# Tail of the GNN layer: residual add by accumulating DMA, stores moved to the sync queue, a separate output buffer for the last node step, earlier statistics for the first node steps

A Trainium2 kernel in raw Bass, reviewed for correctness before it was run.

## The reference

~~~python
import numpy as np
import jax
import jax.numpy as jnp
def _softmax(x, axis=-1):
    return jax.nn.softmax(x, axis=axis)
def _gelu(x):
    return jax.nn.gelu(x, approximate=True)
def _silu(x):
    return jax.nn.silu(x)
def _sigmoid(x):
    return jax.nn.sigmoid(x)
def _layernorm(x, axis=-1, eps=1e-05):
    m = jnp.mean(x, axis=axis, keepdims=True)
    v = jnp.var(x, axis=axis, keepdims=True)
    return (x - m) / jnp.sqrt(v + eps)
def _scatter_add(tgt, idx, src, axis=0):
    return tgt.at[idx].add(src)
def _segment_sum(src, seg, n):
    return jax.ops.segment_sum(src, seg, n)
kernel_name = 'mk_gnn_preln_d1_gnn_r32_b36566'
def setup_inputs(seed: int=0):
    np.random.seed(seed)
    _w = jnp.asarray
    def _rec_inputs():
        import jax
        import jax.numpy as jnp
        _gk = jax.random.key(seed)
        x = -0.000202 + 1 * jax.random.normal(jax.random.fold_in(_gk, 1), (50000, 128), jnp.float32)
        src = jax.random.randint(jax.random.fold_in(_gk, 2), (25000,), 0, 50000, jnp.int32)
        dst = jax.random.randint(jax.random.fold_in(_gk, 3), (25000,), 0, 50000, jnp.int32)
        _o = jnp.argsort(dst, stable=True)
        src = src[_o]
        dst = dst[_o]
        edge_attr_32 = 0.000279952 + 1.00013 * jax.random.normal(jax.random.fold_in(_gk, 11), (25000, 32), jnp.float32)
        node_vec = jax.random.uniform(jax.random.fold_in(_gk, 13), (50000,), jnp.float32, 0.0, 0.999884)
        return (x, src, dst, edge_attr_32, node_vec)
    x, src, dst, edge_attr_32, node_vec = _rec_inputs()
    def _L0_gnn_setup():
        import jax, jax.numpy as jnp
        import numpy as np
        N_NODES = 50000
        N_EDGES = 20000
        HIDDEN = 128
        EDGE_DIM = 32
        def _init_linear(key, fan_in, fan_out):
            kw, kb = jax.random.split(key)
            bound = 1.0 / np.sqrt(fan_in)
            W = jax.random.uniform(kw, (fan_in, fan_out), jnp.float32, -bound, bound)
            b = jax.random.uniform(kb, (fan_out,), jnp.float32, -bound, bound)
            return (W, b)
        def _layernorm(x, gamma, beta, eps=1e-05):
            mu = jnp.mean(x, axis=-1, keepdims=True)
            var = jnp.mean(jnp.square(x - mu), axis=-1, keepdims=True)
            return (x - mu) * jax.lax.rsqrt(var + eps) * gamma + beta
        key = jax.random.key(seed)
        ks = jax.random.split(key, 10)
        node_features = jax.random.normal(ks[0], (N_NODES, HIDDEN), jnp.float32)
        edge_index = jax.random.randint(ks[1], (2, N_EDGES), 0, N_NODES, jnp.int64)
        edge_features = jax.random.normal(ks[2], (N_EDGES, EDGE_DIM), jnp.float32)
        coordination = jax.random.uniform(ks[3], (N_NODES,), jnp.float32)
        msg_in = 2 * HIDDEN + EDGE_DIM + 2
        upd_in = 2 * HIDDEN + 1
        mW1, mb1 = _init_linear(ks[4], msg_in, HIDDEN)
        mW2, mb2 = _init_linear(ks[5], HIDDEN, HIDDEN)
        uW1, ub1 = _init_linear(ks[6], upd_in, HIDDEN)
        uW2, ub2 = _init_linear(ks[7], HIDDEN, HIDDEN)
        ln_gamma = jnp.ones((HIDDEN,), jnp.float32)
        ln_beta = jnp.zeros((HIDDEN,), jnp.float32)
        return {'node_features': node_features, 'edge_index': edge_index, 'edge_features': edge_features, 'coordination': coordination, 'mW1': mW1, 'mb1': mb1, 'mW2': mW2, 'mb2': mb2, 'uW1': uW1, 'ub1': ub1, 'uW2': uW2, 'ub2': ub2, 'ln_gamma': ln_gamma, 'ln_beta': ln_beta}
    _L0_gnn_all = _L0_gnn_setup()
    _L0_gnn_in = {k: v for k, v in _L0_gnn_all.items() if k in ('mW1', 'mb1', 'mW2', 'mb2', 'uW1', 'ub1', 'uW2', 'ub2', 'ln_gamma', 'ln_beta')}
    del _L0_gnn_all
    return {'x': x, 'src': src, 'dst': dst, 'edge_attr_32': edge_attr_32, 'node_vec': node_vec, 'L0_gnn_mW1': _L0_gnn_in['mW1'], 'L0_gnn_mb1': _L0_gnn_in['mb1'], 'L0_gnn_mW2': _L0_gnn_in['mW2'], 'L0_gnn_mb2': _L0_gnn_in['mb2'], 'L0_gnn_uW1': _L0_gnn_in['uW1'], 'L0_gnn_ub1': _L0_gnn_in['ub1'], 'L0_gnn_uW2': _L0_gnn_in['uW2'], 'L0_gnn_ub2': _L0_gnn_in['ub2'], 'L0_gnn_ln_gamma': _L0_gnn_in['ln_gamma'], 'L0_gnn_ln_beta': _L0_gnn_in['ln_beta']}
def reference(x, src, dst, edge_attr_32, node_vec, L0_gnn_mW1, L0_gnn_mb1, L0_gnn_mW2, L0_gnn_mb2, L0_gnn_uW1, L0_gnn_ub1, L0_gnn_uW2, L0_gnn_ub2, L0_gnn_ln_gamma, L0_gnn_ln_beta):
    import jax
    import jax.numpy as jnp
    def _L0_gnn_ref(node_features, edge_index, edge_features, coordination, mW1, mb1, mW2, mb2, uW1, ub1, uW2, ub2, ln_gamma, ln_beta):
        import jax, jax.numpy as jnp
        import numpy as np
        N_NODES = 50000
        N_EDGES = 20000
        HIDDEN = 128
        EDGE_DIM = 32
        def _init_linear(key, fan_in, fan_out):
            kw, kb = jax.random.split(key)
            bound = 1.0 / np.sqrt(fan_in)
            W = jax.random.uniform(kw, (fan_in, fan_out), jnp.float32, -bound, bound)
            b = jax.random.uniform(kb, (fan_out,), jnp.float32, -bound, bound)
            return (W, b)
        def _layernorm(x, gamma, beta, eps=1e-05):
            mu = jnp.mean(x, axis=-1, keepdims=True)
            var = jnp.mean(jnp.square(x - mu), axis=-1, keepdims=True)
            return (x - mu) * jax.lax.rsqrt(var + eps) * gamma + beta
        n_nodes = node_features.shape[0]
        src, dst = (edge_index[0], edge_index[1])
        edge_input = jnp.concatenate([node_features[src], node_features[dst], edge_features, coordination[src][:, None], coordination[dst][:, None]], axis=-1)
        h = jax.nn.silu(edge_input @ mW1 + mb1)
        messages = h @ mW2 + mb2
        aggregated = jax.ops.segment_sum(messages, dst, num_segments=n_nodes)
        update_input = jnp.concatenate([node_features, aggregated, coordination[:, None]], axis=-1)
        u = jax.nn.silu(update_input @ uW1 + ub1)
        upd = u @ uW2 + ub2
        return _layernorm(node_features + upd, ln_gamma, ln_beta)
    edge_index = jnp.stack([src, dst])
    h = jnp.maximum(_layernorm(x, axis=-1), 0.0)
    x = x + _L0_gnn_ref(h, edge_index, edge_attr_32, node_vec, L0_gnn_mW1, L0_gnn_mb1, L0_gnn_mW2, L0_gnn_mb2, L0_gnn_uW1, L0_gnn_ub1, L0_gnn_uW2, L0_gnn_ub2, L0_gnn_ln_gamma, L0_gnn_ln_beta)
    return x
_drawn_inputs = setup_inputs
def setup_inputs(seed=0):
    import zlib
    import numpy as np
    out = dict(_drawn_inputs(seed))
    spreads = {'L0_gnn_ln_gamma': (1.0, 0.2), 'L0_gnn_ln_beta': (0.0, 0.1)}
    factors = {'edge_attr_32': 8.0,
     'node_vec': 8.0,
     'L0_gnn_mW1': 5.093,
     'L0_gnn_mb1': 34.836,
     'L0_gnn_mW2': 4.941,
     'L0_gnn_mb2': 51.506,
     'L0_gnn_ub1': 6.929}
    for name, (base, spread) in spreads.items():
        noise = np.random.default_rng([zlib.crc32(name.encode()), seed]).standard_normal(out[name].shape)
        drawn = base * np.exp(spread * noise) if base else spread * noise
        out[name] = jnp.asarray(drawn.astype(out[name].dtype))
    for name, factor in factors.items():
        out[name] = (out[name] * factor).astype(out[name].dtype)
    return out
~~~

## The kernel before

This version passed the check below.

Parts that the change does not touch are left out, as marked.

~~~python
from contextlib import ExitStack
from itertools import count
import concourse.bass as bass
from concourse import mybir
P = 128
H = 128
EDGE_DIM = 32
NODES = 50000
EDGES = 25000
EPS = 1e-5
E_TILES = 4
E_STEP = E_TILES * P
EDGE_STEPS = -(-EDGES // E_STEP)
EDGES_PAD = EDGE_STEPS * E_STEP
EDGE_PAIRS = -(-EDGE_STEPS // 2)
EDGE_COLS = EDGES_PAD // P
N_TILES = 8
N_STEP = N_TILES * P
NODE_STEPS = -(-NODES // N_STEP)
NODES_PAD = NODE_STEPS * N_STEP
NODE_BLOCKS = NODE_STEPS * N_TILES
ROW = H + 1
FEAT = EDGE_DIM + 2
COORDS = 2 * E_TILES
MSG_ROW = H + 1
WINDOW = 112
SEARCH = 256
PER_LANE = 4
LANES = NODE_BLOCKS // PER_LANE
LANE_EDGES = PER_LANE * E_STEP // N_TILES
SEEN = LANE_EDGES + 2 * SEARCH
MSG_ROWS = EDGES_PAD + P
NO_NODE = NODES_PAD + N_STEP
TABLE_STEPS = -(-(NO_NODE + 1 + P) // N_STEP)
TABLE_ROWS = TABLE_STEPS * N_STEP
DUMMY = TABLE_ROWS - P
EARLY_WINDOWS = (E_STEP - WINDOW - SEARCH) // (LANE_EDGES // PER_LANE) + 1
RING = 4
EARLY_TILES = 3
NODE_LAG = 4
N_APART = 3
BEFORE_FLAG = 1
MAGIC = 0x5F3759DF
ROOT_SCALE, ROOT_A, ROOT_B = 0.7233932484367724, (-3.0692141, 2.756387), (-0.65370209, 0.8934843)
C_IDENT, C_LOWER = 0, P
C_BOUND = 2 * P
C_SEARCH = C_BOUND + PER_LANE + 1
C_BASE = C_SEARCH + PER_LANE + 1
C_DUMMY = C_BASE + NODE_BLOCKS
C_COLS = C_DUMMY + 1
WHOLE, EDGES_ONLY, NODES_ONLY = "whole", "edges", "nodes"
def wait(eng, semaphore, count):
    if isinstance(count, int) and count <= 0:
        return
# ... lines 55 to 69 left out
class Iteration:
# ... lines 71 to 81 left out
    def edge(self, shift):
        return self._step(shift, EDGE_STEPS, self.edges)
    def node(self, shift):
        return self._step(shift - self.lag, NODE_STEPS, self.nodes)
    def edges_upto(self, shift):
# ... lines 87 to 101 left out
    def scaled_apart(self):
# ... lines 103 to 105 left out
        return range(N_TILES // 2 if done.n == NODE_STEPS - 1 else 0, N_TILES)
    def added_apart(self):
        done = self.node(-2)
        return bool(self.scaled_apart()) and done.n < NODE_STEPS - 1
    def stats_before(self):
        return self.n + (EDGE_STEPS - 1 if self.mode == NODES_ONLY else 0)
PIPELINES = {WHOLE: (11, 47, NODE_STEPS + NODE_LAG + 2),
# ... lines 113 to 123 left out
def gnn_layer(nc, rows, x_steps, ends, dst_all, dst_seen, attr, node_vec, mW1, mb1, mW2, mb2, uW1, ub1, uW2, ub2,
              gamma, beta, consts, iota_row, out):
    f32, bf16, i32 = mybir.dt.float32, mybir.dt.bfloat16, mybir.dt.int32
    ALU, ACT, AX = mybir.AluOpType, mybir.ActivationFunctionType, mybir.AxisListType
# ... lines 128 to 132 left out
    msgs = nc.dram_tensor("msgs", (MSG_ROWS, MSG_ROW), f32, kind="Internal").ap()
    msgs_v = msgs[0:EDGES_PAD, :].rearrange("(s p t) f -> s p t f", p=P, t=E_TILES)
    first_dram = nc.dram_tensor("first_dram", (LANES, PER_LANE), i32, kind="Internal").ap()
    table = nc.dram_tensor("table", (TABLE_ROWS, H), f32, kind="Internal").ap()
# ... lines 137 to 139 left out
    with ctx:
        def sb(name, shape, dt=f32):
            return ctx.enter_context(nc.sbuf_tensor(name, shape, dt))
        def pb(name, shape, dt=f32):
            return ctx.enter_context(nc.psum_tensor(name, shape, dt))
        def sem(name):
            return ctx.enter_context(nc.semaphore(name))
# ... lines 147 to 187 left out
        NS = 3 * N_TILES
# ... lines 189 to 222 left out
        msg_loaded = [[sem(f"msg_loaded{b}{h}") for h in range(2)] for b in range(2)]
        stored = [sem(f"stored{b}") for b in range(2)]
        dst_copied, ends_norm_ready = sem("dst_copied"), sem("ends_norm_ready")
        ends_transposed, ends_copied = sem("ends_transposed"), sem("ends_copied")
        hidden_e_summed, hidden_e_ready = sem("hidden_e_summed"), sem("hidden_e_ready")
        msg_summed, msg_ready = sem("msg_summed"), sem("msg_ready")
        x_beta_ready, x_norm_ready = sem("x_beta_ready"), sem("x_norm_ready")
        x_transposed, x_copied = sem("x_transposed"), sem("x_copied")
        match_ready, iota_loaded = sem("match_ready"), sem("iota_loaded")
        hidden_n_summed, hidden_n_ready = sem("hidden_n_summed"), sem("hidden_n_ready")
        update_summed, centred_ready, out_ready = sem("update_summed"), sem("centred_ready"), sem("out_ready")
        half_out, scaled, added = sem("half_out"), sem("scaled"), sem("added")
        ends_stats, x_stats, y_stats = sem("ends_stats"), sem("x_stats"), sem("y_stats")
        stat_ops, rstd_ready = sem("stat_ops"), sem("rstd_ready")
        table_cleared, lone_loaded, lone_equal_ready = sem("table_cleared"), sem("lone_loaded"), sem("lone_equal_ready")
        lone_repeats_ready, lone_row_ready = sem("lone_repeats_ready"), sem("lone_row_ready")
        lone_summed, lone_sums_ready, lone_scattered = sem("lone_summed"), sem("lone_sums_ready"), sem("lone_scattered")
        no_messages = sem("no_messages")
        agg_loaded = [sem(f"agg_loaded{b}") for b in range(2)]
        block = ctx.enter_context(nc.Block())
        def load_flag(eng):
            eng.wait_ge(flag_known, 1)
            return eng.value_load(sorted_near[0:1, 0:1], min_val=0, max_val=1)
        N_FOLD, N_WEIGHTS, N_LATE = 6, 5, 2
        def run_steps(eng, body, scatter=None, after_first=None):
            for n in range(BEFORE_FLAG):
                body(Iteration(EDGES_ONLY, n, 0))
            if after_first:
                after_first()
            flag = load_flag(eng)
            with eng.If(flag > 0):
                run_pipeline(eng, WHOLE, body, BEFORE_FLAG)
            with eng.Else():
# ... lines 256 to 260 left out
        def _(sp):
# ... lines 262 to 268 left out
            def load_attr(s):
                b = s.slot
                wait_apart(sp, hidden_e_summed, s.n - RING + 2, sp_passed)
                if isinstance(s.n, int) and s.n == 0:
                    sp.wait_ge(feat_cleared, 1 + RING // 2)
                sp.dma_start(feat_t[b // 2][0:EDGE_DIM, :, :].rearrange("f s e -> f (s e)"), attr_v[s.pair()]).then_inc(attr_loaded[b // 2], 16)
# ... lines 275 to 277 left out
                wait_apart(sp, hidden_e_summed, s.n - RING + 1, sp_passed)
                for side in range(2):
                    sp.dma_start(feat_t[b // 2][EDGE_DIM + side:EDGE_DIM + side + 1, b % 2, :].rearrange("o (t p) -> o t p", p=P),
                                 coords[b][side * E_TILES:(side + 1) * E_TILES, :]).then_inc(coords_moved[b], 16)
            def load_nodes(k):
                b = k.slot
                wait_apart(sp, x_norm_ready, k.n - RING + 1, sp_passed)
                wait_apart(sp, x_beta_ready, k.n - RING + 1, sp_passed)
                sp.dma_start(x_in[b][:, :, :], x_v[k.n]).then_inc(x_loaded[b], 16)
            def store_last(k):
                wait_apart(sp, out_ready, k.n + 2 - N_APART, sp_passed)
                tail = slice(N_TILES // 2, N_TILES)
                sp.dma_start(out_v[k.n][:, tail, :], y_out[k.half][:, tail, :]).then_inc(stored[k.half], 16)
            def body(it):
                soon, k, done, e, own = it.node(1), it.node(0), it.node(-2), it.edge(-2), it.edge(-1)
                def load_ahead():
                    if further := it.node(5):
                        if it.begins_nodes():
                            for n in range(further.n):
                                load_nodes(Step(n, n, 0))
                        load_nodes(further)
                def load_pairs():
                    if (s := it.edge(2)) and s.slot % 2 == 0:
                        load_edges(s)
                    if (s := it.edge(0)) and s.slot % 2 == 0:
                        load_attr(s)
                def store_messages():
# ... lines 305 to 324 left out
                def load_windows(firsts, windows):
# ... lines 326 to 336 left out
                    if windows.start == 0:
                        return
                    if isinstance(soon.n, int) and soon.n == 0:
                        sp.wait_ge(lone_scattered, 16 * EDGE_COLS)
                    sp.dma_start(agg_in[soon.half][:, :, :], table_v[soon.n]).then_inc(agg_loaded[soon.half], 16)
                soonest, rest = range(EARLY_WINDOWS), range(EARLY_WINDOWS, N_TILES)
                if not k:
# ... lines 344 to 349 left out
                    store_messages()
                    load_row()
                    load_windows(firsts, rest)
                else:
                    firsts = find_windows()
                    load_windows(firsts, soonest)
                    if own:
                        move_coords(own)
                    store_messages()
                    load_row()
                    load_windows(firsts, rest)
                    load_pairs()
                if done and not it.node(-1):
                    sp.wait_ge(half_out, 1)
                    sp.dma_start(out_v[done.n][:, 0:N_TILES // 2, :], y_out[done.half][:, 0:N_TILES // 2, :]).then_inc(stored[done.half], 16)
                    store_last(done)
            def scatter():
                sp.wait_ge(first_loaded, 16)
                sp.wait_ge(tail_cleared, 16)
                for b in range(RING):
                    sp.wait_ge(msg_stored[b], 16 * len(range(b, EDGE_STEPS, RING)))
                with sp.Fori(0, TABLE_STEPS) as s:
                    sp.dma_start(table_clear[s], zeros[:, :, :]).then_inc(table_cleared, 16)
                with sp.Fori(0, EDGE_COLS) as i:
                    sp.wait_ge(lone_scattered, 16 * i)
                    sp.dma_start(lone_msg[:, :], msgs[bass.ds(P * i, P), :]).then_inc(lone_loaded, 16)
                    sp.dma_start(lone_own[:, :], dst_all.rearrange("(i p o) -> i p o", p=P, o=1)[i]).then_inc(lone_loaded, 16)
# ... lines 377 to 390 left out
            sp.dma_start(first_edge[:, :], first_dram.rearrange("(o a) b -> o (a b)", o=1)).then_inc(first_loaded, 16)
            run_steps(sp, body, scatter)
            for b in range(2):
                sp.wait_ge(stored[b], 16 * ((NODE_STEPS + 1 - b) // 2 + (b == (NODE_STEPS - 1) % 2)))
        @block.gpsimd
        def _(pool):
            nc.gpsimd.memset(zeros[:, :, :], 0.0).then_inc(zeros_made, 1)
            def gather(s, t, side, dst):
                nc.gpsimd.indirect_dma_start(
                    out=dst, out_offset=None, in_=rows,
                    in_offset=bass.IndirectOffsetOnAxis(ap=end_idx[s.slot // 2][:, s.slot % 2, t, side:side + 1], axis=0),
                ).then_inc(gathered[s.slot], 16)
            def add_apart(it):
                done = it.node(-2)
                pool.wait_ge(x_beta_ready, done.n + 1)
                for half in range(2):
                    pool.wait_ge(scaled, 2 * (done.n - (NODE_STEPS - N_APART)) + half + 1)
                    tiles = slice(half * N_TILES // 2, (half + 1) * N_TILES // 2)
                    nc.gpsimd.tensor_tensor(y_out[done.half][:, tiles, :], y_out[done.half][:, tiles, :], x_beta[done.slot][:, tiles, :],
                                            ALU.add).then_inc(added, 1)
            def body(it):
                new = it.edge(0)
                if it.added_apart():
                    add_apart(it)
                if new:
                    wait_apart(pool, edge_loaded[new.slot // 2], (new.fills4 + 1) * 16, pool_passed)
                    wait_apart(pool, ends_norm_ready, new.n - RING + 1, pool_passed)
                    wait_apart(pool, coords_turned, new.n - RING + 1, pool_passed)
                    for t in range(E_TILES):
                        gather(new, t, 0, ends_in[new.slot][:, 0, t, :])
                        gather(new, t, 1, ends_in[new.slot][:, 1, t, :])
            def scatter():
                pool.wait_ge(table_cleared, 16 * TABLE_STEPS)
                with pool.Fori(0, EDGE_COLS) as i:
                    wait_apart(pool, lone_row_ready, i + 1, pool_passed)
                    wait_apart(pool, lone_sums_ready, i + 1, pool_passed)
                    nc.gpsimd.indirect_dma_start(
                        out=table, out_offset=bass.IndirectOffsetOnAxis(ap=lone_row[:, 0:1], axis=0),
                        in_=lone_sums[:, :], in_offset=None, compute_op=ALU.add,
                    ).then_inc(lone_scattered, 16)
            run_steps(pool, body, scatter)
        @block.tensor
        def _(pe):
# ... lines 434 to 452 left out
            def body(it):
                near, k, own, e = it.node(1), it.node(0), it.edge(-1), it.edge(-2)
                def begin_messages():
                    if not e:
                        return
                    pe.wait_ge(ends_copied, e.n + 1)
                    wait(pe, msg_ready, e.n)
                    nc.tensor.matmul(ps_e[:, :], w_src[:, :], ends_t[:, 0:E_STEP], start=True, stop=False)
                    nc.tensor.matmul(ps_e[:, :], w_dst[:, :], ends_t[:, E_STEP:], start=False, stop=False)
# ... lines 462 to 464 left out
                def turn_coords():
                    if not own:
                        return
                    pe.wait_ge(gathered[own.slot], (own.fills4 + 1) * 32 * E_TILES)
                    wait(pe, coords_copied, own.n)
                    nc.tensor.transpose(ps_f[0:COORDS, 0:P], ends_in[own.slot][:, :, :, H].rearrange("p s t -> p (s t)"), ident).then_inc(coords_turned, 1)
                def turn_nodes(edges_copied):
                    if not near:
                        return
                    pe.wait_ge(x_norm_ready, near.n + 1)
                    wait(pe, x_copied, near.n)
                    if not it.turns_first():
                        wait(pe, ends_copied, edges_copied)
                    turned = ps_upd if it.turns_first() else ps_t
                    for j in range(N_TILES):
                        last = nc.tensor.transpose(turned[:, cols(j)], x_norm[near.half][:, j, :], ident)
                    last.then_inc(x_transposed, 1)
                def end_messages():
                    if not e:
# ... lines 484 to 491 left out
                def turn_ends(nodes_copied):
                    if not own:
                        return
                    pe.wait_ge(ends_norm_ready, own.n + 1)
                    wait(pe, ends_copied, own.n)
                    wait(pe, x_copied, nodes_copied)
                    for t in range(2 * E_TILES):
                        last = nc.tensor.transpose(ps_t[:, cols(t)], ends_norm[own.half][:, t, :], ident)
# ... lines 500 to 519 left out
                pe.wait_ge(x_copied, k.n + 1)
                pe.wait_ge(coord_loaded[k.half], 16 * (k.fills2 + 1))
                if isinstance(k.n, int) and k.n == 0:
                    pe.wait_ge(coord_rows_loaded, 32)
                if it.mode == NODES_ONLY:
                    pe.wait_ge(agg_loaded[k.half], 16 * (k.fills2 + 1))
                for half in range(2):
                    tiles = range(half * E_TILES, (half + 1) * E_TILES)
                    bank = slice(half * E_STEP, (half + 1) * E_STEP)
                    wait(pe, hidden_n_ready, 2 * k.n - 1 + half)
                    nc.tensor.matmul(ps_hid[:, bank], w_node[:, :], h_t[k.half][:, bank], start=True, stop=False)
                    pe.wait_ge(match_ready, 2 * k.n + 1 + half)
# ... lines 532 to 539 left out
                for half in range(2):
                    wait(pe, centred_ready, 2 * k.n - 1 + half)
                    pe.wait_ge(hidden_n_ready, 2 * k.n + 1 + half)
                    tiles = range(half * E_TILES, (half + 1) * E_TILES)
# ... lines 544 to 556 left out
        def _(act):
# ... lines 558 to 575 left out
            act.wait_ge(weights_multiplied, 1)
            nc.scalar.activation(w_msg_t[:, :], ps_t[:, 0:P], ACT.Copy).then_inc(weights_copied, 1)
            act.wait_ge(weights_multiplied, 2)
            nc.scalar.activation(w_fold[:, :], ps_hid[:, 0:P], ACT.Copy)
            nc.scalar.activation(fold_bias[:, 0, :], ps_hid[:, E_STEP:E_STEP + P], ACT.Copy).then_inc(weights_copied, 1)
            act.wait_ge(node_bias_ready, 1)
            act.wait_ge(weights_loaded, 16 * N_WEIGHTS)
            def body(it):
                later, near, k, own, e = it.node(2), it.node(1), it.node(0), it.edge(-1), it.edge(-2)
                further, done = it.node(5), it.node(-2)
                was = (it.phase - 1) % RING
                def load_nodes():
                    if not further:
                        return
                    act.wait_ge(x_norm_ready, further.n - RING + 1)
                    act.wait_ge(x_beta_ready, further.n - RING + 1)
                    act.dma_start(x_in[further.slot][:, :, :], x_v[further.n]).then_inc(x_loaded[further.slot], 16)
                def store_nodes():
                    if not done:
                        return
                    if it.added_apart():
                        act.wait_ge(added, 2 * (done.n - (NODE_STEPS - N_APART)) + 2)
                    else:
                        act.wait_ge(out_ready, done.n + 1)
                    act.dma_start(out_v[done.n], y_out[done.half][:, :, :]).then_inc(stored[done.half], 16)
                def scale_centred():
                    tiles = it.scaled_apart()
                    if not tiles:
                        return
                    act.wait_ge(centred_ready, 2 * done.n + 2)
                    act.wait_ge(rstd_ready, 2 * it.stats_before() - 1)
                    act.wait_ge(stored[done.half], 16 * done.fills2)
                    for j in tiles:
                        last = nc.scalar.activation(y_out[done.half][:, j, :], centred[done.half][:, j, :], ACT.Copy,
                                                    scale=rstd[was][:, 2 * E_TILES + N_TILES + j:2 * E_TILES + N_TILES + j + 1])
                        if j % (N_TILES // 2) == N_TILES // 2 - 1:
                            last.then_inc(scaled, 1)
                def norm(dst, source, c, function=ACT.Identity):
                    return nc.scalar.activation(dst, source, function, bias=minus[was][:, c:c + 1], scale=rstd[was][:, c:c + 1])
                def activate_edges():
                    if not e:
                        return
                    act.wait_ge(hidden_e_summed, e.n + 1)
                    wait(act, msg_summed, e.n)
                    nc.scalar.activation(hidden_e[:, :], ps_e[:, :], ACT.Silu, bias=mb1_col[:, :]).then_inc(hidden_e_ready, 1)
                def copy_coords():
                    if not own:
                        return
                    act.wait_ge(coords_turned, own.n + 1)
                    wait(act, hidden_e_summed, own.n - RING + 1)
                    nc.scalar.activation(coords[own.slot][:, :], ps_f[0:COORDS, 0:P], ACT.Copy).then_inc(coords_copied, 1)
                def copy_nodes():
                    if not near:
                        return
                    act.wait_ge(x_transposed, near.n + 1)
                    wait(act, update_summed, 2 * near.n - 2)
                    turned = ps_upd if it.turns_first() else ps_t
                    nc.scalar.activation(h_t[near.half][:, :], turned[:, :], ACT.Identity, bias=b2_col[:, :]).then_inc(x_copied, 1)
                def evict_messages():
                    if not e:
                        return
                    act.wait_ge(msg_summed, e.n + 1)
                    wait(act, msg_stored[e.slot], 16 * e.fills4)
                    nc.scalar.activation(msg[e.slot][:, :, 0:H], ps_e[:, :].rearrange("p (t h) -> p t h", t=E_TILES), ACT.Copy).then_inc(msg_ready, 1)
                def norm_ends(tiles):
                    if not own:
# ... lines 642 to 648 left out
                def begin_ends():
                    act.wait_ge(edge_loaded[own.slot // 2], (own.fills4 + 1) * 16)
                    wait(act, msg_stored[own.slot], 16 * own.fills4)
                    nc.scalar.activation(msg[own.slot][:, :, H:H + 1], end_idx[own.slot // 2][:, own.slot % 2, :, 1:2], ACT.Copy).then_inc(dst_copied, 1)
                    act.wait_ge(rstd_ready, 2 * it.stats_before())
                    act.wait_ge(gathered[own.slot], (own.fills4 + 1) * 32 * E_TILES)
                    wait(act, ends_transposed, own.n - 1)
                def copy_ends():
                    if not own:
                        return
                    act.wait_ge(ends_transposed, own.n + 1)
                    wait(act, hidden_e_summed, own.n)
                    nc.scalar.activation(ends_t[:, :], ps_t[:, :], ACT.Relu).then_inc(ends_copied, 1)
                def norm_nodes(tiles=range(N_TILES)):
                    if not later:
                        return
                    if tiles.start == 0:
                        act.wait_ge(rstd_ready, 2 * it.stats_before())
                        act.wait_ge(x_loaded[later.slot], 16 * (later.fills4 + 1))
                        wait(act, x_transposed, later.n - 1)
                    for j in tiles:
                        last = norm(x_norm[later.half][:, j, :], x_in[later.slot][:, j, :], 2 * E_TILES + j, ACT.Relu)
# ... lines 671 to 700 left out
                for half in range(2):
# ... lines 702 to 704 left out
                    act.wait_ge(hidden_n_summed, 2 * k.n + 1 + half)
                    wait(act, update_summed, 2 * k.n - 1 + half)
                    nc.scalar.activation(hidden_n[:, bank], ps_hid[:, bank], ACT.Silu, bias=node_bias[:, :]).then_inc(hidden_n_ready, 1)
                copy_ends()
# ... lines 709 to 712 left out
        STAT_OPS = 7
        MEAN, SQUARES = 1, 2
        BIAS_AT = 32
        HALF = N_TILES // 2
        X_AT = 2 * E_TILES
        Y_AT = X_AT + N_TILES
        @block.vector
        def _(dve):
            V = nc.vector
# ... lines 722 to 736 left out
            dve.wait_ge(search_ops, 2)
            V.tensor_tensor(first_f[:, :], below[:, :], search_from, ALU.add).then_inc(search_ops, 1)
            V.tensor_reduce(wrong[:, 0:1], step_down[:, :], AX.X, ALU.max)
            V.tensor_reduce(wrong[:, 1:2], below[:, :], AX.X, ALU.max)
# ... lines 741 to 744 left out
            V.tensor_scalar(limits[:, 1:2], wrong[:, 1:2], -float(2 * SEARCH - 1), None, ALU.add)
            V.tensor_scalar(wrong[:, 2:3], limits[:, 0:1], -1.0, 1.0, ALU.mult, ALU.add).then_inc(search_ops, 1)
            dve.wait_ge(search_ops, 5)
            V.tensor_copy(wrong[:, 1:2], limits[:, 1:2])
            V.tensor_reduce(limits[:, 2:3], held[:, :], AX.X, ALU.max).then_inc(search_ops, 1)
            dve.wait_ge(search_ops, 6)
            V.tensor_scalar(wrong[:, 3:4], limits[:, 2:3], -float(WINDOW), None, ALU.add).then_inc(search_ops, 1)
            dve.wait_ge(search_ops, 7)
            V.tensor_reduce(worst[0:LANES, :], wrong[:, :], AX.X, ALU.max).then_inc(worst_ready, 1)
# ... lines 754 to 782 left out
            def body(it):
# ... lines 784 to 789 left out
                def centre(j):
                    if not prev:
                        return
                    if j == 0:
# ... lines 794 to 796 left out
                        else:
                            wait(dve, out_ready, prev.n - 1)
                        if isinstance(prev.n, int) and prev.n == 0:
                            dve.wait_ge(late_loaded, 16 * N_LATE)
# ... lines 801 to 804 left out
                def match_nodes(half):
                    if not k:
                        return
                    if it.mode == WHOLE:
                        dve.wait_ge(msg_loaded[k.half][half], 16 * HALF * (k.fills2 + 1))
                    if half == 0:
                        wait(dve, hidden_n_summed, 2 * k.n - 2)
                        if isinstance(k.n, int) and k.n == 0:
                            dve.wait_ge(iota_loaded, 16)
                    tiles = slice(half * HALF, (half + 1) * HALF)
                    V.scalar_tensor_tensor(match[k.half][0:WINDOW, tiles, :], iota[0:WINDOW, tiles, :],
                                           const[0:WINDOW, bass.ds(C_BASE + N_TILES * k.n, 1)],
                                           msg_in[k.half][0:WINDOW, tiles, H:H + 1].broadcast_to([WINDOW, HALF, P]),
                                           ALU.add, ALU.is_equal).then_inc(match_ready, 1)
                def finish(j):
                    if not done or it.added_apart():
                        return
                    if j == 0:
                        dve.wait_ge(centred_ready, 2 * done.n + 2)
                        dve.wait_ge(rstd_ready, 2 * it.stats_before())
                        dve.wait_ge(x_beta_ready, done.n + 1)
                        wait(dve, stored[done.half], 16 * done.fills2)
                    apart = it.scaled_apart()
                    if j in apart:
                        if j == apart.start:
                            dve.wait_ge(scaled, 2 * N_APART - 1)
                        if j % HALF:
                            return
                        tiles = slice(j, j + HALF)
                        last = V.tensor_tensor(y_out[done.half][:, tiles, :], y_out[done.half][:, tiles, :], x_beta[done.slot][:, tiles, :], ALU.add)
                        if j == HALF:
                            last.then_inc(out_ready, 1)
                        return
                    last = V.scalar_tensor_tensor(y_out[done.half][:, j, :], centred[done.half][:, j, :], rstd[was][:, Y_AT + j:Y_AT + j + 1],
                                                  x_beta[done.slot][:, j, :], ALU.mult, ALU.add)
                    if j == HALF - 1 and isinstance(done.n, int) and done.n == NODE_STEPS - 1:
                        last.then_inc(half_out, 1)
                    if j == N_TILES - 1:
                        last.then_inc(out_ready, 1)
                def add_beta(half):
                    if not later:
                        return
                    if half == 0:
                        if k:
                            dve.wait_ge(x_loaded[later.slot], 16 * (later.fills4 + 1))
                        wait(dve, out_ready, later.n - RING + 1)
                        if isinstance(later.n, int) and later.n == 0:
                            dve.wait_ge(late_loaded, 16 * N_LATE)
                    tiles = slice(half * HALF, (half + 1) * HALF)
                    last = V.tensor_tensor(x_beta[later.slot][:, tiles, :], x_in[later.slot][:, tiles, :],
                                           beta_row[:, :, :].broadcast_to([P, HALF, H]), ALU.add)
                    if half == 1:
                        last.then_inc(x_beta_ready, 1)
                def x_stat(n, j, into):
                    if not n:
                        return
                    if j == 0:
                        dve.wait_ge(x_loaded[n.slot], 16 * (n.fills4 + 1))
                    last = pair_stats(into, X_AT + j, x_in[n.slot][:, j:j + 2, :])
                    if j == N_TILES - 2:
                        last.then_inc(x_stats, 1)
                def y_stat(j):
                    if not prev:
                        return
                    if j % HALF == 0:
                        dve.wait_ge(update_summed, 2 * prev.n + 1 + j // HALF)
                    last = pair_stats(own_stats, Y_AT + j, ps_upd[:, j * P:(j + 2) * P].rearrange("p (t f) -> p t f", f=H))
                    if j == N_TILES - 2:
                        last.then_inc(y_stats, 1)
                late = it.late()
                def between(j):
                    if late:
                        centre(j)
                        centre(j + 1)
                    elif k:
                        x_stat(ahead, j, next_stats)
                if late:
                    match_nodes(0)
                    for j in range(0, N_TILES, 2):
                        y_stat(j)
                    match_nodes(1)
                else:
                    for j in range(0, N_TILES, 2):
                        y_stat(j)
                        finish(j)
                        finish(j + 1)
                    match_nodes(0)
                    match_nodes(1)
                    for j in range(N_TILES):
                        centre(j)
                if nxt and it.begins_nodes():
                    for j in range(0, N_TILES, 2):
                        x_stat(nxt, j, own_stats)
                if not k:
                    if ahead:
                        wait(dve, rstd_ready, 2 * it.stats_before())
                    for j in range(0, N_TILES, 2):
                        x_stat(ahead, j, next_stats)
                    add_beta(0)
                    add_beta(1)
                if new:
                    dve.wait_ge(gathered[new.slot], (new.fills4 + 1) * 32 * E_TILES)
                    for c in range(0, 2 * E_TILES, 2):
                        side, t = divmod(c, E_TILES)
                        last = pair_stats(own_stats, c, ends_in[new.slot][:, side, t:t + 2, 0:H])
                    last.then_inc(ends_stats, 1)
                if not (new or nxt or prev):
                    return
                base = it.stats_before() * STAT_OPS
                lo = 0 if new else X_AT if nxt else Y_AT
                hi = Y_AT + N_TILES if prev else Y_AT if nxt else X_AT
                at = slice(lo, hi)
                if new:
                    dve.wait_ge(ends_stats, new.n + 1)
                if nxt:
                    dve.wait_ge(x_stats, nxt.n + 1)
                wait(dve, rstd_ready, 2 * it.stats_before())
                if late:
                    dve.wait_ge(y_stats, prev.n + 1)
                V.tensor_scalar(var[:, at], own_stats[:, at, SQUARES], 1.0 / H, EPS, ALU.mult, ALU.add).then_inc(stat_ops, 1)
                between(0)
                dve.wait_ge(stat_ops, base + 1)
                V.tensor_scalar(guess[:, at].bitcast(i32), var[:, at].bitcast(i32), -0.5, MAGIC, ALU.mult, ALU.add).then_inc(stat_ops, 1)
                between(2)
                dve.wait_ge(stat_ops, base + 2)
# ... lines 930 to 934 left out
                dve.wait_ge(stat_ops, base + 4)
                V.scalar_tensor_tensor(root_p[:, at], root_e[:, at], ROOT_A[0], root_e[:, at], ALU.add, ALU.mult).then_inc(stat_ops, 1)
                V.scalar_tensor_tensor(root_q[:, at], root_e[:, at], ROOT_B[0], root_e[:, at], ALU.add, ALU.mult).then_inc(stat_ops, 1)
                dve.wait_ge(stat_ops, base + 5)
                V.scalar_tensor_tensor(root_r[:, at], root_p[:, at], ROOT_A[1], guess[:, at], ALU.add, ALU.mult).then_inc(stat_ops, 1)
                if k and not late:
                    add_beta(0)
                dve.wait_ge(stat_ops, base + 7)
                wait(dve, ends_norm_ready, it.edges_upto(-RING))
                wait(dve, x_norm_ready, it.nodes_upto(-1))
                V.scalar_tensor_tensor(rstd[b][:, at], root_q[:, at], ROOT_B[1], root_r[:, at], ALU.add, ALU.mult).then_inc(rstd_ready, 1)
                if k and not late:
                    add_beta(1)
                dve.wait_ge(rstd_ready, 2 * it.stats_before() + 1)
                V.scalar_tensor_tensor(minus[b][:, at], own_stats[:, at, MEAN], -1.0, rstd[b][:, at], ALU.mult, ALU.mult).then_inc(rstd_ready, 1)
                if late:
                    for j in range(N_TILES):
# ... lines 952 to 954 left out
            def scatter():
                V.memset(msg_in[0][0:WINDOW, :, :], 0.0)
                V.memset(msg_in[1][0:WINDOW, :, :], 0.0).then_inc(no_messages, 1)
                with dve.Fori(0, EDGE_COLS) as i:
# ... lines 959 to 961 left out
                    dve.wait_ge(lone_equal_ready, i + 1)
                    V.tensor_scalar(lone_repeats[:, :], lone_upto[:, :], -1.0, float(DUMMY + P), ALU.add, ALU.mult).then_inc(lone_repeats_ready, 1)
                    dve.wait_ge(lone_repeats_ready, i + 1)
                    V.scalar_tensor_tensor(lone_row[:, :], lone_repeats[:, :], dummy_row, lone_own[:, :], ALU.min, ALU.max).then_inc(lone_row_ready, 1)
# ... lines 966 to 969 left out
def kernel(x, src, dst, edge_attr_32, node_vec, L0_gnn_mW1, L0_gnn_mb1, L0_gnn_mW2, L0_gnn_mb2, L0_gnn_uW1,
# ... lines 971 to 1011 left out
    args = [nc.dram_tensor(n, a.shape, mybir.dt.from_np(a.dtype), kind="ExternalInput").ap() for n, a in arrays.items()]
    out = nc.dram_tensor("out", (NODE_STEPS * P, N_TILES * H), mybir.dt.float32, kind="ExternalOutput").ap()
# ... lines 1014 to 1018 left out
~~~

## The change

The change shortens the start and end of the pipeline. For node steps 46 and 47, the residual add moves from a GpSimd `tensor_tensor` to an accumulating DMA from `x_beta` into `y_out`, and the sync engine issues their stores so that the scalar engine is not held up. The last node step writes its result into the idle `x_norm[1]`, so it need not wait for the store of step 46 to leave `y_out[0]`. In the first two node steps, the statistics of the node tile ahead are taken before the vector engine waits for gathered edges.

~~~diff
--- before.py
+++ after.py
@@ -239,8 +239,10 @@
         lone_summed, lone_sums_ready, lone_scattered = sem("lone_summed"), sem("lone_sums_ready"), sem("lone_scattered")
         no_messages = sem("no_messages")
         agg_loaded = [sem(f"agg_loaded{b}") for b in range(2)]
         block = ctx.enter_context(nc.Block())
+        def out_tile(n):
+            return x_norm[1] if isinstance(n.n, int) and n.n == NODE_STEPS - 1 else y_out[n.half]
         def load_flag(eng):
             eng.wait_ge(flag_known, 1)
             return eng.value_load(sorted_near[0:1, 0:1], min_val=0, max_val=1)
         N_FOLD, N_WEIGHTS, N_LATE = 6, 5, 2
@@ -286,9 +288,9 @@
                 sp.dma_start(x_in[b][:, :, :], x_v[k.n]).then_inc(x_loaded[b], 16)
             def store_last(k):
                 wait_apart(sp, out_ready, k.n + 2 - N_APART, sp_passed)
                 tail = slice(N_TILES // 2, N_TILES)
-                sp.dma_start(out_v[k.n][:, tail, :], y_out[k.half][:, tail, :]).then_inc(stored[k.half], 16)
+                sp.dma_start(out_v[k.n][:, tail, :], out_tile(k)[:, tail, :]).then_inc(stored[k.half], 16)
             def body(it):
                 soon, k, done, e, own = it.node(1), it.node(0), it.node(-2), it.edge(-2), it.edge(-1)
                 def load_ahead():
                     if further := it.node(5):
@@ -358,11 +360,14 @@
                     store_messages()
                     load_row()
                     load_windows(firsts, rest)
                     load_pairs()
+                if it.added_apart():
+                    sp.wait_ge(added, 32 * (done.n - (NODE_STEPS - N_APART)) + 32)
+                    sp.dma_start(out_v[done.n], y_out[done.half][:, :, :]).then_inc(stored[done.half], 16)
                 if done and not it.node(-1):
                     sp.wait_ge(half_out, 1)
-                    sp.dma_start(out_v[done.n][:, 0:N_TILES // 2, :], y_out[done.half][:, 0:N_TILES // 2, :]).then_inc(stored[done.half], 16)
+                    sp.dma_start(out_v[done.n][:, 0:N_TILES // 2, :], out_tile(done)[:, 0:N_TILES // 2, :]).then_inc(stored[done.half], 16)
                     store_last(done)
             def scatter():
                 sp.wait_ge(first_loaded, 16)
                 sp.wait_ge(tail_cleared, 16)
@@ -399,20 +404,18 @@
                 nc.gpsimd.indirect_dma_start(
                     out=dst, out_offset=None, in_=rows,
                     in_offset=bass.IndirectOffsetOnAxis(ap=end_idx[s.slot // 2][:, s.slot % 2, t, side:side + 1], axis=0),
                 ).then_inc(gathered[s.slot], 16)
-            def add_apart(it):
-                done = it.node(-2)
+            def add_apart(done):
                 pool.wait_ge(x_beta_ready, done.n + 1)
                 for half in range(2):
                     pool.wait_ge(scaled, 2 * (done.n - (NODE_STEPS - N_APART)) + half + 1)
                     tiles = slice(half * N_TILES // 2, (half + 1) * N_TILES // 2)
-                    nc.gpsimd.tensor_tensor(y_out[done.half][:, tiles, :], y_out[done.half][:, tiles, :], x_beta[done.slot][:, tiles, :],
-                                            ALU.add).then_inc(added, 1)
+                    nc.gpsimd.dma_start(y_out[done.half][:, tiles, :], x_beta[done.slot][:, tiles, :], accum_op=ALU.add).then_inc(added, 16)
             def body(it):
                 new = it.edge(0)
                 if it.added_apart():
-                    add_apart(it)
+                    add_apart(it.node(-2))
                 if new:
                     wait_apart(pool, edge_loaded[new.slot // 2], (new.fills4 + 1) * 16, pool_passed)
                     wait_apart(pool, ends_norm_ready, new.n - RING + 1, pool_passed)
                     wait_apart(pool, coords_turned, new.n - RING + 1, pool_passed)
@@ -590,24 +593,24 @@
                     act.wait_ge(x_norm_ready, further.n - RING + 1)
                     act.wait_ge(x_beta_ready, further.n - RING + 1)
                     act.dma_start(x_in[further.slot][:, :, :], x_v[further.n]).then_inc(x_loaded[further.slot], 16)
                 def store_nodes():
-                    if not done:
-                        return
-                    if it.added_apart():
-                        act.wait_ge(added, 2 * (done.n - (NODE_STEPS - N_APART)) + 2)
-                    else:
-                        act.wait_ge(out_ready, done.n + 1)
+                    if not done or it.added_apart():
+                        return
+                    act.wait_ge(out_ready, done.n + 1)
                     act.dma_start(out_v[done.n], y_out[done.half][:, :, :]).then_inc(stored[done.half], 16)
                 def scale_centred():
                     tiles = it.scaled_apart()
                     if not tiles:
                         return
                     act.wait_ge(centred_ready, 2 * done.n + 2)
                     act.wait_ge(rstd_ready, 2 * it.stats_before() - 1)
-                    act.wait_ge(stored[done.half], 16 * done.fills2)
+                    if it.added_apart():
+                        act.wait_ge(stored[done.half], 16 * done.fills2)
+                    else:
+                        act.wait_ge(x_transposed, done.n)
                     for j in tiles:
-                        last = nc.scalar.activation(y_out[done.half][:, j, :], centred[done.half][:, j, :], ACT.Copy,
+                        last = nc.scalar.activation(out_tile(done)[:, j, :], centred[done.half][:, j, :], ACT.Copy,
                                                     scale=rstd[was][:, 2 * E_TILES + N_TILES + j:2 * E_TILES + N_TILES + j + 1])
                         if j % (N_TILES // 2) == N_TILES // 2 - 1:
                             last.then_inc(scaled, 1)
                 def norm(dst, source, c, function=ACT.Identity):
@@ -822,21 +825,24 @@
                     if j == 0:
                         dve.wait_ge(centred_ready, 2 * done.n + 2)
                         dve.wait_ge(rstd_ready, 2 * it.stats_before())
                         dve.wait_ge(x_beta_ready, done.n + 1)
-                        wait(dve, stored[done.half], 16 * done.fills2)
+                        if isinstance(done.n, int) and done.n == NODE_STEPS - 1:
+                            dve.wait_ge(x_transposed, done.n)
+                        else:
+                            wait(dve, stored[done.half], 16 * done.fills2)
                     apart = it.scaled_apart()
                     if j in apart:
                         if j == apart.start:
                             dve.wait_ge(scaled, 2 * N_APART - 1)
                         if j % HALF:
                             return
                         tiles = slice(j, j + HALF)
-                        last = V.tensor_tensor(y_out[done.half][:, tiles, :], y_out[done.half][:, tiles, :], x_beta[done.slot][:, tiles, :], ALU.add)
+                        last = V.tensor_tensor(out_tile(done)[:, tiles, :], out_tile(done)[:, tiles, :], x_beta[done.slot][:, tiles, :], ALU.add)
                         if j == HALF:
                             last.then_inc(out_ready, 1)
                         return
-                    last = V.scalar_tensor_tensor(y_out[done.half][:, j, :], centred[done.half][:, j, :], rstd[was][:, Y_AT + j:Y_AT + j + 1],
+                    last = V.scalar_tensor_tensor(out_tile(done)[:, j, :], centred[done.half][:, j, :], rstd[was][:, Y_AT + j:Y_AT + j + 1],
                                                   x_beta[done.slot][:, j, :], ALU.mult, ALU.add)
                     if j == HALF - 1 and isinstance(done.n, int) and done.n == NODE_STEPS - 1:
                         last.then_inc(half_out, 1)
                     if j == N_TILES - 1:
@@ -871,13 +877,14 @@
                     last = pair_stats(own_stats, Y_AT + j, ps_upd[:, j * P:(j + 2) * P].rearrange("p (t f) -> p t f", f=H))
                     if j == N_TILES - 2:
                         last.then_inc(y_stats, 1)
                 late = it.late()
+                first_nodes = k and isinstance(k.n, int) and k.n < 2
                 def between(j):
                     if late:
                         centre(j)
                         centre(j + 1)
-                    elif k:
+                    elif k and not first_nodes:
                         x_stat(ahead, j, next_stats)
                 if late:
                     match_nodes(0)
                     for j in range(0, N_TILES, 2):
@@ -901,8 +908,12 @@
                     for j in range(0, N_TILES, 2):
                         x_stat(ahead, j, next_stats)
                     add_beta(0)
                     add_beta(1)
+                if first_nodes:
+                    dve.wait_ge(rstd_ready, 2 * it.stats_before())
+                    for j in range(0, N_TILES, 2):
+                        x_stat(ahead, j, next_stats)
                 if new:
                     dve.wait_ge(gathered[new.slot], (new.fills4 + 1) * 32 * E_TILES)
                     for c in range(0, 2 * E_TILES, 2):
                         side, t = divmod(c, E_TILES)
~~~

## The check

The check is the build for the chip, then a run in the instruction-level simulator with its race detector on. The run must end, and the outputs must be finite and agree with the reference within bounds. The ways it can end:

A. it passes
B. a data race: two accesses to the same memory (SBUF, PSUM or DRAM) that nothing orders, a PSUM bank conflict among them
C. a semaphore race: a wait that different increments can meet, or an increment or clear that is not ordered with a wait and can change what the wait sees
D. deadlock or hang: instructions wait on each other for ever, whether the build finds the cycle, the simulator stops, or the run times out
E. NaN or inf turns up in an output or on the way
F. wrong values: finite, but they differ from the reference by more than the check allows
G. a read of memory that was never written or still holds another tile's data, or an access out of bounds
H. the build refuses the kernel: no space, an operand or instruction that the hardware rules do not allow, or a check of the builder such as low-precision accumulation
I. the chip stops the program with an error

## The review, before the run

Sizes: `NODE_STEPS` and `EDGE_STEPS` are both 49. With `NODE_LAG` 4 in WHOLE mode, `done` is 46, 47 and 48 in iterations 52, 53 and 54. `added_apart` holds for 46 and 47. All three are unrolled, so `n` is an int there.

**Last step in `x_norm[1]`.**
- Step 47 is the last user of that buffer, since step 48 normalises into `x_norm[0]`.
- PE raises `x_transposed` once per node, so `wait_ge(x_transposed, done.n)` = 48 covers the transposes of step 47. Both writers, ACT and DVE, wait on it.
- ACT fills tiles 4–7 and DVE fills tiles 0–3, so the two are disjoint. DVE's add waits `scaled` >= 5, and ACT gives 2+2+1.
- The dtype must be f32, because `x_norm` is transposed into `ps_upd`, which also accumulates f32. The HWDGE store therefore needs no cast.

**Store counts.** `stored[0]` receives 25 stores plus one extra half, which is 26×16, as the final SP wait expects. `stored[1]` gets 24. The stores of 46 and 48 may now overlap on `stored[0]`, but only the final total is waited on after them. `store_last` needs `out_ready` >= 47: 46 ordinary steps plus the last.

**Deadlock.** SP's new wait comes after its loads for iteration 52, and no later load depends on it. ACT no longer waits for `added`.

**First-node statistics.** `next_stats` is rewritten only after `rstd_ready` >= `2 * it.stats_before()`, the same guard as the `not k` branch. The load of node 4 is issued in iteration 3, so the earlier `x_loaded` wait can be met. The `x_stats` counts stay in order.

**Accumulating DMA.** It is issued from GpSimd, which is the queue that supports accumulation. Each run is 512 f32 per partition. The halves are disjoint, `scaled` orders ACT's writes before each half, and `x_beta_ready` covers the source. Neither `x_beta` slot is written again. The arithmetic is the same f32 add.

**Least trusted: the semaphore `added`.** It used to be raised by 1 by in-order GpSimd instructions. Now four DMAs raise it by 16 each: 46.0, 46.1, 47.0 and 47.1. SP waits for an intermediate value, `sp.wait_ge(added, 32 * (done.n - (NODE_STEPS - N_APART)) + 32)`, which is 32 for step 46.

That wait is sound only if no DMA of step 47 can raise `added` before both DMAs of step 46 have landed. `add_apart` for 47 waits only for `x_beta_ready` >= 48 and `scaled` >= 3 before its first DMA. `scaled` 3 comes from ACT's `scale_centred`, which waits for `centred_ready` >= 96, `rstd_ready` and `stored[1]` >= 368. That last value is the store of step 45.

None of the visible waits leads back to the completion of step 46's DMAs or to SP passing its wait. The old ACT wait on `added` in `store_nodes` gave some order, and it has been removed.

So 46.0 and 47.0 can supply the 32 while 46.1 is still in flight. SP would then store `y_out[0]` with its upper half not yet added. The Trainium skill's page "DMA: Bandwidth & Descriptors" says that DMAs in one queue do not complete in order and asks for one semaphore per in-flight slot. In this kernel `gathered[slot]` and `msg_loaded[b][h]` follow this.

In simulated time, a whole iteration probably separates the two steps, so the values would likely be right. A detector that reasons about order rather than time should object to the wait. An `added` semaphore per half of `y_out` would remove the doubt.

Remaining risks are small: the builder might refuse an SBUF-to-SBUF accumulate, or the detector might treat one GpSimd queue as in order and let this pass.

A 0.26, B 0.07, C 0.56, D 0.02, E 0.01, F 0.02, G 0.01, H 0.04, I 0.01.

Forecast: C.

## The result

The version failed with a semaphore race.

~~~text
SemaphoreRace: Pool (I-2358) increments semaphore 175:added from 32 to 48 and is not ordered after SP (I-1317)'s wait for it >= 32, which can be met by Pool (I-2353) (incremented it to 16), Pool (I-2355) (incremented it to 32) and also by Pool (I-2355) (incremented it to 32) and this update: on hardware the wait may pass after either.
~~~

## The repair

A later version passed the same check. Against the failing version:

~~~diff
--- before.py
+++ after.py
@@ -225,19 +225,20 @@
         dst_copied, ends_norm_ready = sem("dst_copied"), sem("ends_norm_ready")
         ends_transposed, ends_copied = sem("ends_transposed"), sem("ends_copied")
         hidden_e_summed, hidden_e_ready = sem("hidden_e_summed"), sem("hidden_e_ready")
         msg_summed, msg_ready = sem("msg_summed"), sem("msg_ready")
         x_beta_ready, x_norm_ready = sem("x_beta_ready"), sem("x_norm_ready")
         x_transposed, x_copied = sem("x_transposed"), sem("x_copied")
         match_ready, iota_loaded = sem("match_ready"), sem("iota_loaded")
         hidden_n_summed, hidden_n_ready = sem("hidden_n_summed"), sem("hidden_n_ready")
         update_summed, centred_ready, out_ready = sem("update_summed"), sem("centred_ready"), sem("out_ready")
-        half_out, scaled, added = sem("half_out"), sem("scaled"), sem("added")
+        half_out, scaled = sem("half_out"), sem("scaled")
+        added = [sem(f"added{b}") for b in range(2)]
         ends_stats, x_stats, y_stats = sem("ends_stats"), sem("x_stats"), sem("y_stats")
         stat_ops, rstd_ready = sem("stat_ops"), sem("rstd_ready")
         table_cleared, lone_loaded, lone_equal_ready = sem("table_cleared"), sem("lone_loaded"), sem("lone_equal_ready")
         lone_repeats_ready, lone_row_ready = sem("lone_repeats_ready"), sem("lone_row_ready")
         lone_summed, lone_sums_ready, lone_scattered = sem("lone_summed"), sem("lone_sums_ready"), sem("lone_scattered")
         no_messages = sem("no_messages")
         agg_loaded = [sem(f"agg_loaded{b}") for b in range(2)]
         block = ctx.enter_context(nc.Block())
         def out_tile(n):
@@ -356,19 +357,19 @@
                     firsts = find_windows()
                     load_windows(firsts, soonest)
                     if own:
                         move_coords(own)
                     store_messages()
                     load_row()
                     load_windows(firsts, rest)
                     load_pairs()
                 if it.added_apart():
-                    sp.wait_ge(added, 32 * (done.n - (NODE_STEPS - N_APART)) + 32)
+                    sp.wait_ge(added[done.half], 32)
                     sp.dma_start(out_v[done.n], y_out[done.half][:, :, :]).then_inc(stored[done.half], 16)
                 if done and not it.node(-1):
                     sp.wait_ge(half_out, 1)
                     sp.dma_start(out_v[done.n][:, 0:N_TILES // 2, :], out_tile(done)[:, 0:N_TILES // 2, :]).then_inc(stored[done.half], 16)
                     store_last(done)
             def scatter():
                 sp.wait_ge(first_loaded, 16)
                 sp.wait_ge(tail_cleared, 16)
                 for b in range(RING):
@@ -404,19 +405,19 @@
                 nc.gpsimd.indirect_dma_start(
                     out=dst, out_offset=None, in_=rows,
                     in_offset=bass.IndirectOffsetOnAxis(ap=end_idx[s.slot // 2][:, s.slot % 2, t, side:side + 1], axis=0),
                 ).then_inc(gathered[s.slot], 16)
             def add_apart(done):
                 pool.wait_ge(x_beta_ready, done.n + 1)
                 for half in range(2):
                     pool.wait_ge(scaled, 2 * (done.n - (NODE_STEPS - N_APART)) + half + 1)
                     tiles = slice(half * N_TILES // 2, (half + 1) * N_TILES // 2)
-                    nc.gpsimd.dma_start(y_out[done.half][:, tiles, :], x_beta[done.slot][:, tiles, :], accum_op=ALU.add).then_inc(added, 16)
+                    nc.gpsimd.dma_start(y_out[done.half][:, tiles, :], x_beta[done.slot][:, tiles, :], accum_op=ALU.add).then_inc(added[done.half], 16)
             def body(it):
                 new = it.edge(0)
                 if it.added_apart():
                     add_apart(it.node(-2))
                 if new:
                     wait_apart(pool, edge_loaded[new.slot // 2], (new.fills4 + 1) * 16, pool_passed)
                     wait_apart(pool, ends_norm_ready, new.n - RING + 1, pool_passed)
                     wait_apart(pool, coords_turned, new.n - RING + 1, pool_passed)
                     for t in range(E_TILES):
~~~

## Why

**The numbers.** `NODE_STEPS` is 49 and `N_APART` is 3, so `added_apart` can hold only for node steps 46 and 47. In each, `add_apart` issues two accumulating DMAs, one per half of the tiles, and each ends in `.then_inc(added, 16)`. The one semaphore `added` therefore receives four increments of 16: 46 first half, 46 second half, 47 first half, 47 second half.

SP waits with `sp.wait_ge(added, 32 * (done.n - (NODE_STEPS - N_APART)) + 32)`. That is 32 for step 46 and 64 for step 47. The 64 is the total, so it can only mean that all four DMAs are done. The 32 is an intermediate value, and any two of the DMAs can supply it.

**The message.** By count, I-2353 (to 16) and I-2355 (to 32) are the two DMAs of step 46. I-2358 (32 to 48) is the first DMA of step 47. SP's I-1317 is the wait for 32. The tool says that this wait can be met by the two DMAs of step 46, and equally by I-2355 together with I-2358, which leaves I-2353 out. SP would then store `y_out[0]` although one half of the residual add had not been reported complete.

**Why nothing orders them.** GpSimd issues the DMAs of step 47 after `x_beta_ready` >= 48 and `scaled` >= 3. Neither is a wait on step 46's DMAs. ACT raises `scaled` to 3 after `centred_ready`, `rstd_ready` and `stored[1]` >= 368. That last value counts 23 stores, up to step 45. No wait in the lines shown leads from SP passing its wait for 32 to I-2358.

**What the earlier version had.** ACT's `store_nodes` waited `added` >= 2 for step 46 before it stored. ACT reached its scaling for step 47 in a later trip, and GpSimd needed that scaling for `scaled` >= 3. So the increments of step 47 came after the wait for step 46. In addition, the increments came from GpSimd compute instructions, not from DMAs. The change removed ACT's wait from this chain and made the increments DMA completions in the same step.

**The repair.** `added = [sem(f"added{b}") for b in range(2)]` gives each of the two `y_out` buffers its own semaphore, picked by `done.half`. The DMAs raise `added[done.half]`, and SP waits `sp.wait_ge(added[done.half], 32)`. Step 46 uses index 0 and step 47 index 1, so each semaphore receives exactly two increments in the run. 32 is now the full count, and no other DMA can contribute to it. This is a cure: the wait now means that both adds into that buffer have landed.

Every line of the repair belongs to this, the edited declaration of `half_out, scaled` included. The output in `x_norm[1]`, the stores on SP, the accumulating DMAs and the earlier statistics for the first node steps stay as they were. They passed with the later version.

**Not settled.** The report stops at the race, so it does not show whether any value came out wrong. It does not say how far apart the two steps' DMAs were in simulated time. The calls inside ACT's `body` stand in lines left out, so the order through ACT in the earlier version rests on its trips following one another.

## On a chip

It could do harm on a chip: the Trainium skill's page "DMA: Bandwidth & Descriptors" reports that when two DMAs in flight share a semaphore, early engine completions of the later one can fill the count before the earlier has fully landed. If that happened here, part of step 46's rows could be stored without the add of `x_beta`, and nothing in the kernel would report it. Each step 47 DMA is issued only after ACT has scaled the tiles it adds into, so the window may seldom open; nothing shown measures it.

## The review in hindsight

The review was right on the letter and the line. The deciding step was to write out the four increments and see that 32 is an intermediate value, then to ask whether anything leads "back to the completion of step 46's DMAs or to SP passing its wait".

It gave 46.0 and 47.0 as the pair that meets the wait. The tool names the second DMA of step 46 with the first of step 47. The fault is the same, but the review listed only one of the possible pairs.

"The old ACT wait on `added` in `store_nodes` gave some order" understates the matter. That wait, followed in a later trip by the scaling that raises `scaled` to 3, put the whole of step 47's adds after it. Spelling the chain out would have shown that its removal took away the order and could have made the forecast firmer than 0.56.

The repair it proposed, an `added` semaphore per half of `y_out`, is the one that passed, with half read as `done.half`, the buffer index; the two tile halves of one buffer share a semaphore.

## What to carry to other kernels

When a compute instruction that raises a semaphore is replaced by a DMA, recount every wait on that semaphore and ask which sets of increments can reach each value. A wait on the total of all increments cannot be met while one of them is missing; for a wait on an intermediate value, check that each later DMA is issued after that wait or after the earlier DMAs are known to have completed. When a wait moves from one engine to another, trace which later producers the old waiter was holding back. The Trainium skill's page "DMA: Bandwidth & Descriptors" advises one semaphore per in-flight slot, and that is the form that passed here.
